# A change to a kernel

A Trainium2 kernel in Tile. Each change is traced through the code before it is run; then its result is given, and at the end why.

## The inputs

From the reference program:

~~~python
kernel_name = 'mk_seq_preln_d1_jaxref_r4_40e712'
~~~

The reference program's inputs, by name, type and shape:

~~~text
L0_attn_x: float32 [8, 512, 256]
L0_attn_ln1_w: float32 [256]
L0_attn_ln1_b: float32 [256]
L0_attn_q_w: float32 [64, 256]
L0_attn_q_b: float32 [64]
L0_attn_k_w: float32 [64, 256]
L0_attn_k_b: float32 [64]
L0_attn_v_w: float32 [256, 256]
L0_attn_v_b: float32 [256]
L0_attn_o_w: float32 [256, 256]
L0_attn_o_b: float32 [256]
L0_attn_ln2_w: float32 [256]
L0_attn_ln2_b: float32 [256]
L0_attn_f1_w: float32 [1024, 256]
L0_attn_f1_b: float32 [1024]
L0_attn_f2_w: float32 [256, 1024]
L0_attn_f2_b: float32 [256]
L0_ffn_W_fc: float32 [1024, 256]
L0_ffn_ln_w: float32 [1024]
L0_ffn_ln_b: float32 [1024]
L0_ffn_W_proj: float32 [256, 1024]
~~~

## The kernel

This version passes the check below.

~~~python
from contextlib import ExitStack
import concourse.bass as bass
import concourse.tile as tile
from concourse import mybir
from concourse.masks import make_identity
from concourse._compat import with_exitstack
F32 = mybir.dt.float32
F32R = mybir.dt.float32r
AF = mybir.ActivationFunctionType
ALU = mybir.AluOpType
AX = mybir.AxisListType
P = 128
S = 512
NT = S // P
D = 256
ND = D // P
F = 64
H = 1024
NH = H // P
EPS_LN = 1e-5
EPS_ATTN = 1e-6
EPS_Q = 1e-6
ZB = 4
YB = 4
W = dict(load=-17, A=-9.0, norm=-1.5, zT1=0.4, res=4.0, qk=1.0, v0=1.5, v1=2.1, bias0=4.9, bias1=5.6,
         sc=3.2, scd=0.4, av=5.1, avd=0.5, f1z0=-1.2, f1z1=-0.7, dn1=1.4, f1r0=6.8, f1r1=7.2, f1e0=0.1, f1e1=0.2,
         F2=10.2, f2z0=-1.2, f2z1=-0.8, dn2=1.4, f2r0=7.8, f2r1=8.2, f2e0=1.0, f2e1=1.2, f2o=1.4,
         vo=1.2, ld1=1.0, p1=1.1, p1o=3.0, p2=-3.0, p2o=-2.5)
@with_exitstack
def block_kernel(ctx, tc, x, ln1_w, ln1_b, qT, q_b, kT, k_b, v_w, v_b, oT, o_b, ln2_w, ln2_b,
                 f1T, f1_b, f2T, f2_b, fcT, lnf_w, lnf_b, prT, out):
    nc = tc.nc
    NS = x.shape[0] // S
    PS = bass.MemoryType.PSUM
    cp = ctx.enter_context(tc.tile_pool(name="const", bufs=1))
    wk = ctx.enter_context(tc.tile_pool(name="work", bufs=1))
    pp = ctx.enter_context(tc.tile_pool(name="psum", bufs=1, space=PS))
    def wtile(shape, tag, bufs, dtype=F32):
        return wk.tile(shape, dtype, name=tag, tag=tag, bufs=bufs)
    def ps_m(shape, name):
        return pp.tile(shape, F32, name=name, tag="m", bufs=2)
    def ps_fc():
        return pp.tile([P, S], F32, name="fc", tag="fc", bufs=2)
    def ps_prep(shape, name):
        return pp.tile(shape, F32, name=name, tag="acc2", bufs=2)
    def ps_acc(i):
        return pp.tile([P, 2, D], F32, name=f"acc{i}", tag=f"acc{i}", bufs=2)
    ident = cp.tile([P, P], F32, name="ident")
    make_identity(nc, ident)
    ones = cp.tile([P, P], F32, name="ones")
    nc.vector.memset(ones, 1.0)
    mask = cp.tile([P, P], F32, name="mask")
    nc.gpsimd.memset(mask, 1.0)
    nc.gpsimd.affine_select(out=mask, in_=mask, compare_op=ALU.is_ge, fill=0.0, base=0,
                            pattern=[[1, P]], channel_multiplier=-1)
    mhalf = cp.tile([P, NT], F32, name="mhalf")
    nc.vector.memset(mhalf, -0.5)
    def split(dst_hi, dst_lo, src):
        nc.scalar.activation(dst_hi, src, AF.Copy)
        nc.vector.tensor_tensor(dst_lo, src, dst_hi.bitcast(F32), ALU.subtract)
    def load_x(s):
        xt = wtile([P, NT, D], "x", 5)
        nc.sync.dma_start(out=xt, in_=x[s * S:(s + 1) * S, :].rearrange("(t p) d -> p t d", p=P))
        return xt
    def cols(src, n, name):
        t = cp.tile([P, n], F32, name=name)
        nc.sync.dma_start(out=t, in_=src.rearrange("(c p) -> p c", p=P))
        return t
    def bcast(src, name):
        t = cp.tile([P, D], F32, name=name)
        nc.sync.dma_start(out=t, in_=src.partition_broadcast(P))
        return t
    pre = {0: load_x(0)}
    qk_raw = wtile([P, ND, P], "y", YB)
    nc.sync.dma_start(out=qk_raw[:, :, 0:F], in_=qT.rearrange("(c p) f -> p c f", p=P))
    nc.sync.dma_start(out=qk_raw[:, :, F:P], in_=kT.rearrange("(c p) f -> p c f", p=P))
    l1w = cols(ln1_w, ND, "l1w")
    l1b = cols(ln1_b, ND, "l1b")
    vbc = cols(v_b, ND, "vbc")
    qkb = cp.tile([P, 1], F32, name="qkb")
    nc.sync.dma_start(out=qkb[0:F, :], in_=q_b[:, None])
    nc.sync.dma_start(out=qkb[F:P, :], in_=k_b[:, None])
    v_raw = wtile([P, ND, D], "y", YB)
    nc.sync.dma_start(out=v_raw, in_=v_w.rearrange("(c p) d -> p c d", p=P))
    o_raw = wtile([P, ND, D], "y", YB)
    nc.sync.dma_start(out=o_raw, in_=oT.rearrange("(c p) e -> p c e", p=P))
    ob = bcast(o_b, "ob")
    f2b = bcast(f2_b, "f2b")
    pre[1] = load_x(1)
    qk_hi = cp.tile([P, ND, P], F32R, name="qk_hi")
    qk_lo = cp.tile([P, ND, P], F32R, name="qk_lo")
    vo_hi = cp.tile([P, ND, D], F32R, name="vo_hi")
    vo_lo = cp.tile([P, ND, D], F32R, name="vo_lo")
    one_row = cp.tile([P, P], F32R, name="one_row")
    bvo = cp.tile([P, D], F32R, name="bvo")
    def split_scaled(dst_hi, dst_lo, src, w):
        nc.scalar.activation(dst_hi, src, AF.Copy, scale=w)
        nc.vector.scalar_tensor_tensor(dst_lo, src, w, dst_hi.bitcast(F32), ALU.mult, ALU.subtract)
    def prep_qk():
        pb = ps_m([P, 1], "pb")
        for d in range(ND):
            nc.tensor.matmul(pb, qk_raw[:, d, :], l1b[:, d:d + 1], start=(d == 0), stop=(d == ND - 1))
        nc.vector.tensor_tensor(qkb, pb, qkb, ALU.add)
        for d in range(ND):
            split_scaled(qk_hi[:, d, :], qk_lo[:, d, :], qk_raw[:, d, :], l1w[:, d:d + 1])
    def prep_vo():
        vo = wtile([P, ND, D], "y", YB)
        pv = ps_prep([P, ND, D], "pv")
        for d in range(ND):
            for m in range(ND):
                nc.tensor.matmul(pv[:, d, :], v_raw[:, m, d * P:(d + 1) * P], o_raw[:, m, :],
                                 start=(m == 0), stop=(m == ND - 1))
        nc.vector.tensor_copy(vo, pv)
        for d in range(ND):
            split_scaled(vo_hi[:, d, :], vo_lo[:, d, :], vo[:, d, :], l1w[:, d:d + 1])
        rep = wtile([P, 2, ND, P], "ysq", 3)
        for d in range(ND):
            nc.vector.tensor_scalar(rep[:, 0, d, :], ones, l1b[:, d:d + 1], None, ALU.mult)
            nc.vector.tensor_scalar(rep[:, 1, d, :], ones, vbc[:, d:d + 1], None, ALU.mult)
        pbv = ps_prep([P, D], "pbv")
        for d in range(ND):
            nc.tensor.matmul(pbv, rep[:, 0, d, :], vo[:, d, :], start=(d == 0), stop=False)
        for m in range(ND):
            nc.tensor.matmul(pbv, rep[:, 1, m, :], o_raw[:, m, :], start=False, stop=(m == ND - 1))
        nc.vector.memset(one_row.bitcast(F32), 0.0)
        nc.vector.memset(one_row[0:1, :].bitcast(F32), 1.0)
        nc.vector.memset(one_row[32:33, :].bitcast(F32), 1.0)
        nc.vector.memset(bvo.bitcast(F32), 0.0)
        nc.vector.tensor_copy(bvo[0:1, :], pbv[0:1, :])
        bh = wtile([P, D], "bh", 1, F32R)
        nc.vector.tensor_copy(bh[32:33, :], pbv[32:33, :])
        nc.vector.tensor_tensor(bvo[32:33, :], pbv[32:33, :], bh[32:33, :].bitcast(F32), ALU.subtract)
    f1_hi = cp.tile([P, ND, H], F32R, name="f1_hi")
    f1_lo = cp.tile([P, ND, H], F32R, name="f1_lo")
    f2_hi = cp.tile([P, NH, D], F32R, name="f2_hi")
    f2_lo = cp.tile([P, NH, D], F32R, name="f2_lo")
    fcq = cp.tile([P, ND, H], F32R, name="fcq")
    prq = cp.tile([P, NH, D], F32R, name="prq")
    ub = cp.tile([P, D], F32, name="ub")
    cb = cp.tile([P, D], F32, name="cb")
    b1 = cp.tile([P, NH], F32, name="b1")
    l2w = cols(ln2_w, ND, "l2w")
    l2b = cols(ln2_b, ND, "l2b")
    nc.sync.dma_start(out=b1, in_=f1_b.rearrange("(c p) -> p c", p=P))
    lfw = cols(lnf_w, NH, "lfw")
    lfb = cols(lnf_b, NH, "lfb")
    def load_halves(srcs):
        raws = []
        for i, src in enumerate(srcs):
            raw = wtile([P, S], ("yh", "yl")[i % 2], 5)
            nc.sync.dma_start(out=raw, in_=src)
            raws.append(raw)
        return raws
    def halves_in(w):
        v = w.rearrange("(c p) h -> p c h", p=P)
        return [v[:, d, i * S:(i + 1) * S] for d in range(ND) for i in range(H // S)]
    def halves_out(w):
        v = w.rearrange("(c p) d -> p c d", p=P)
        return [v[:, 2 * i:2 * i + 2, :] for i in range(NH // 2)]
    def flat(w):
        v = w.rearrange("p a b -> p (a b)")
        return [v[:, i * S:(i + 1) * S] for i in range(v.shape[1] // S)]
    raws = {}
    def load_f1():
        raws["f1"] = load_halves(halves_in(f1T))
        raws["f2"] = load_halves(halves_out(f2T))
    def prep_f1():
        for i, raw in enumerate(raws["f1"]):
            split_scaled(flat(f1_hi)[i], flat(f1_lo)[i], raw, l2w[:, i // 2:i // 2 + 1])
        pb = ps_prep([P, NH], "pb1")
        for c in range(NH):
            for d in range(ND):
                raw = raws["f1"][2 * d + c * P // S]
                o = c * P % S
                nc.tensor.matmul(pb[:, c:c + 1], raw[:, o:o + P], l2b[:, d:d + 1],
                                 start=(d == 0), stop=(d == ND - 1))
        nc.vector.tensor_tensor(b1, pb, b1, ALU.add)
    def prep_f1_out():
        for i, raw in enumerate(raws["f2"]):
            split(flat(f2_hi)[i], flat(f2_lo)[i], raw)
    def ternary(dst, srcs, n):
        raws = load_halves(srcs)
        part = wtile([P, 4], "part", 2)
        for i, raw in enumerate(raws):
            ab = wtile([P, S], "y", YB)
            nc.scalar.activation(ab, raw, AF.Abs, accum_out=part[:, i:i + 1])
        pg = ps_prep([P, 4], "pg")
        nc.tensor.matmul(pg, ones, part, start=True, stop=True)
        thr = wtile([P, 3], "thr", 2)
        nc.vector.tensor_reduce(thr[:, 0:1], pg, AX.X, ALU.add)
        nc.vector.tensor_scalar(thr[:, 1:2], thr[:, 0:1], 0.5 / n, 0.5 * EPS_Q, ALU.mult, ALU.add)
        nc.vector.tensor_scalar(thr[:, 2:3], thr[:, 1:2], -1.0, None, ALU.mult)
        for i, raw in enumerate(raws):
            neg = wtile([P, S], "y", YB)
            nc.gpsimd.tensor_scalar(neg, raw, thr[:, 2:3], 1.0, ALU.is_lt, ALU.mult)
            nc.vector.scalar_tensor_tensor(flat(dst)[i], raw, thr[:, 1:2], neg, ALU.is_gt, ALU.subtract)
    def prep_f2():
        ternary(fcq, halves_in(fcT), float(H * D))
    def prep_f2_out():
        ternary(prq, halves_out(prT), float(H * D))
        rep = wtile([P, NH, P], "ysq", 3)
        nc.vector.tensor_copy(rep[:, :, 0:F], lfw[:, :, None].to_broadcast([P, NH, F]))
        nc.vector.tensor_copy(rep[:, :, F:P], lfb[:, :, None].to_broadcast([P, NH, F]))
        pu = ps_prep([P, D], "pu")
        for c in range(NH):
            nc.tensor.matmul(pu, rep[:, c, :], prq[:, c, :].bitcast(F32), start=(c == 0), stop=(c == NH - 1))
        uc = wtile([P, D], "bh", 1)
        nc.vector.tensor_copy(uc, pu)
        for row, dst in ((0, ub), (F, cb)):
            pr = ps_prep([P, D], "pr")
            nc.tensor.matmul(pr, ones[row:row + 1, :], uc[row:row + 1, :], start=True, stop=True)
            nc.vector.tensor_copy(dst, pr)
    steps = []
    def at(time, fn, *args):
        steps.append((time, len(steps), fn, args))
    class Seq:
        pass
    def stats_tile(g, src, t):
        nc.vector.bn_stats(g.st[:, t, :], src[:, t, :])
        nc.vector.bn_aggr(g.mv[:, t, :], g.st[:, t, :])
    def stats_begin(g):
        g.st = wtile([P, NT, 6], "st", 4)
        g.mv = wtile([P, NT, 2], "mv", 6)
        g.ve = wtile([P, NT], "ve", 4)
        g.r = wtile([P, NT], "r", 6)
    def stats_rsqrt(g, sl):
        nc.gpsimd.tensor_scalar(g.ve[:, sl], g.mv[:, sl, 1], EPS_LN, 1.0, ALU.add, ALU.mult)
        nc.gpsimd.tensor_tensor(g.r[:, sl], g.ve[:, sl], mhalf[:, sl], ALU.pow)
    def zT_begin(g):
        g.zh = wtile([P, ND, S], "zT_hi", ZB, F32R)
        g.zl = wtile([P, ND, S], "zT_lo", ZB, F32R)
    def zT_half(g, src, q):
        pt = ps_m([P, ND, 2, P], "pt")
        for i in range(2):
            t = 2 * q + i
            zn = wtile([P, D], "zn", 4)
            nc.vector.tensor_scalar(zn, src[:, t, :], g.mv[:, t, 0:1], g.r[:, t:t + 1], ALU.subtract, ALU.mult)
            for d in range(ND):
                nc.tensor.transpose(pt[:, d, i, :], zn[:, d * P:(d + 1) * P], ident)
        sl = slice(q * 2 * P, (q + 1) * 2 * P)
        split(g.zh[:, :, sl], g.zl[:, :, sl], pt.rearrange("p d i t -> p d (i t)"))
    def a_load(g):
        g.x = wtile([P, NT, D], "x", 5)
        nc.sync.dma_start(out=g.x, in_=x[g.s * S:(g.s + 1) * S, :].rearrange("(t p) d -> p t d", p=P))
    def a_norm(g):
        stats_begin(g)
        for t in range(NT):
            stats_tile(g, g.x, t)
        nc.gpsimd.tensor_scalar(g.ve, g.mv[:, :, 1], 1.0 + EPS_LN, EPS_LN * EPS_LN, ALU.mult, ALU.add)
        nc.gpsimd.tensor_tensor(g.r, g.ve, mhalf, ALU.pow)
    def a_zT(g, q):
        if q == 0:
            zT_begin(g)
        zT_half(g, g.x, q)
    def a_res(g):
        ve = wtile([P, NT], "ve", 4)
        r = wtile([P, NT], "r", 6)
        nm = wtile([P, NT], "nm", 2)
        nc.gpsimd.tensor_scalar(ve, g.mv[:, :, 1], EPS_LN, 1.0, ALU.add, ALU.mult)
        nc.gpsimd.tensor_tensor(r, ve, mhalf, ALU.pow)
        nc.gpsimd.tensor_scalar(nm, g.mv[:, :, 0], -1.0, 0.0, ALU.mult, ALU.add)
        g.xl = wtile([P, NT, D], "xl", 2)
        for t in range(NT):
            nc.gpsimd.tensor_scalar(g.xl[:, t, :], g.x[:, t, :], nm[:, t:t + 1], r[:, t:t + 1], ALU.add, ALU.mult)
    def a_bias(g, q):
        sl = slice(2 * q, 2 * q + 2)
        nc.gpsimd.tensor_tensor(g.xl[:, sl, :], g.xl[:, sl, :], ob[:, None, :].to_broadcast([P, 2, D]), ALU.add)
        nc.gpsimd.tensor_tensor(g.x[:, sl, :], g.x[:, sl, :], f2b[:, None, :].to_broadcast([P, 2, D]), ALU.add)
    def a_qk(g):
        pq = ps_m([P, S], "pq")
        mms = []
        for d in range(ND):
            mms += [(qk_hi[:, d, :], g.zh[:, d, :]), (qk_lo[:, d, :], g.zh[:, d, :]), (qk_hi[:, d, :], g.zl[:, d, :])]
        for i, (a, b) in enumerate(mms):
            nc.tensor.matmul(pq, a, b, start=(i == 0), stop=(i == len(mms) - 1))
        e = wtile([P, S], "e", 1)
        rl = wtile([P, S], "rl", 1)
        nc.scalar.activation(e, pq, AF.Exp, bias=qkb)
        nc.scalar.activation(rl, pq, AF.Relu, bias=qkb)
        nc.vector.scalar_tensor_tensor(rl, e, 1.0, rl, ALU.min, ALU.add)
        fh = wtile([P, S], "fh", 1, F32R)
        fl = wtile([P, S], "fl", 1, F32R)
        split(fh, fl, rl)
        g.m1 = wtile([P, S], "m1", 1, F32R)
        g.m2 = wtile([P, S], "m2", 1, F32R)
        g.kk = wtile([P, S], "kk", 1, F32R)
        for dst, src in ((g.m1[0:F, :], fh[0:F, :]), (g.m1[F:P, :], fh[0:F, :]), (g.kk[0:F, :], fh[F:P, :]),
                         (g.kk[F:P, :], fl[F:P, :]), (g.m2[0:F, :], fl[0:F, :]), (g.m2[F:P, :], fl[0:F, :])):
            nc.sync.dma_start(out=dst.bitcast(F32), in_=src.bitcast(F32))
    def a_v(g, q):
        if q == 0:
            g.vh = wtile([P, NT, D + 2], "vh", 1, F32R)
            g.vl = wtile([P, NT, D + 2], "vl", 1, F32R)
            nc.vector.memset(g.vh[:, :, D:D + 1].bitcast(F32), 1.0)
            nc.vector.memset(g.vh[:, :, D + 1:D + 2].bitcast(F32), 0.0)
            nc.vector.memset(g.vl[:, :, D:D + 2].bitcast(F32), 0.0)
        pv = ps_m([P, 2, D], "pvv")
        for i in range(2):
            tsl = slice((2 * q + i) * P, (2 * q + i + 1) * P)
            mms = [(one_row, bvo)]
            for d in range(ND):
                mms += [(g.zh[:, d, tsl], vo_hi[:, d, :]), (g.zh[:, d, tsl], vo_lo[:, d, :]),
                        (g.zl[:, d, tsl], vo_hi[:, d, :])]
            for j, (a, b) in enumerate(mms):
                nc.tensor.matmul(pv[:, i, :], a, b, start=(j == 0), stop=(j == len(mms) - 1))
        split(g.vh[:, 2 * q:2 * q + 2, 0:D], g.vl[:, 2 * q:2 * q + 2, 0:D], pv)
    def a_score(g, j):
        if j == 0:
            g.dg = wtile([P, NT, P], "dg", 1)
            g.dh = wtile([P, NT, P], "dh", 1, F32R)
            g.dl = wtile([P, NT, P], "dl", 1, F32R)
            g.ah, g.al = [], []
        i0 = min(j, NT - 2)
        n = (NT - i0) * P
        sc = ps_m([P, S], "sc")
        kj = g.kk[:, j * P:(j + 1) * P]
        nc.tensor.matmul(sc[:, :n], kj, g.m1[:, i0 * P:], start=True, stop=False)
        nc.tensor.matmul(sc[:, :n], kj, g.m2[:, i0 * P:], start=False, stop=True)
        o = (j - i0) * P
        nc.vector.tensor_tensor(g.dg[:, j, :], sc[:, o:o + P], mask, ALU.mult)
        if j < NT - 1:
            w = n - P
            hi = wtile([P, w], f"ah{j}", 1, F32R)
            lo = wtile([P, w], f"al{j}", 1, F32R)
            split(hi, lo, sc[:, P:n])
            g.ah.append(hi)
            g.al.append(lo)
        else:
            split(g.dh, g.dl, g.dg)
    def a_av(g, t):
        if t == 0:
            stats_begin(g)
        av = ps_m([P, D + 2], "av")
        mms = []
        for j in range(t + 1):
            if j == t:
                a_h, a_l = g.dh[:, t, :], g.dl[:, t, :]
            else:
                sl = slice((t - j - 1) * P, (t - j) * P)
                a_h, a_l = g.ah[j][:, sl], g.al[j][:, sl]
            mms += [(a_h, g.vh[:, j, :]), (a_h, g.vl[:, j, :]), (a_l, g.vh[:, j, :])]
        for i, (a, b) in enumerate(mms):
            nc.tensor.matmul(av, a, b, start=(i == 0), stop=(i == len(mms) - 1))
        den = wtile([P, 2], "den", 4)
        nc.vector.tensor_scalar(den[:, 0:1], av[:, D:D + 1], EPS_ATTN, None, ALU.add)
        nc.vector.reciprocal(den[:, 1:2], den[:, 0:1])
        nc.vector.scalar_tensor_tensor(g.xl[:, t, :], av[:, 0:D], den[:, 1:2], g.xl[:, t, :], ALU.mult, ALU.add)
        stats_tile(g, g.xl, t)
        if t % 2:
            stats_rsqrt(g, slice(t - 1, t + 1))
    def accumulate(accs, c, pairs):
        for t in range(NT):
            dst = accs[t // 2][:, t % 2, :]
            tsl = slice(t * P, (t + 1) * P)
            for i, (a, b) in enumerate(pairs):
                nc.tensor.matmul(dst, a[:, tsl], b, start=(c == 0 and i == 0 and t % 2 == 0),
                                 stop=(c == NH - 1 and i == len(pairs) - 1), skip_group_check=True)
    def f1_zT(g, q):
        if q == 0:
            zT_begin(g)
        zT_half(g, g.xl, q)
    def f1_up(g, c):
        if c == 0:
            g.accs = [ps_acc(1) for _ in range(NT // 2)]
        csl = slice(c * P, (c + 1) * P)
        ph = ps_fc()
        mms = []
        for d in range(ND):
            mms += [(f1_hi[:, d, csl], g.zh[:, d, :]), (f1_lo[:, d, csl], g.zh[:, d, :]),
                    (f1_hi[:, d, csl], g.zl[:, d, :])]
        for i, (a, b) in enumerate(mms):
            nc.tensor.matmul(ph, a, b, start=(i == 0), stop=(i == len(mms) - 1))
        y = wtile([P, S], "y", YB)
        nc.scalar.activation(y, ph, AF.Gelu, bias=b1[:, c:c + 1])
        g.yh[c] = wtile([P, S], "yh", 5, F32R)
        g.yl[c] = wtile([P, S], "yl", 5, F32R)
        split(g.yh[c], g.yl[c], y)
    def f1_res(g, q):
        sl = slice(2 * q, 2 * q + 2)
        nc.gpsimd.tensor_tensor(g.x[:, sl, :], g.x[:, sl, :], g.xl[:, sl, :], ALU.add)
    def f1_down(g, c):
        accumulate(g.accs, c, [(g.yh[c], f2_hi[:, c, :]), (g.yh[c], f2_lo[:, c, :]), (g.yl[c], f2_hi[:, c, :])])
    def f1_end(g, q):
        if q == 0:
            stats_begin(g)
        nc.vector.tensor_tensor(g.x[:, 2 * q:2 * q + 2, :], g.accs[q], g.x[:, 2 * q:2 * q + 2, :], ALU.add)
        for t in (2 * q, 2 * q + 1):
            stats_tile(g, g.x, t)
        stats_rsqrt(g, slice(2 * q, 2 * q + 2))
    def f2_zT(g, q):
        if q == 0:
            zT_begin(g)
        zT_half(g, g.x, q)
        g.zh2, g.zl2 = g.zh, g.zl
    def f2_res(g, q):
        sl = slice(2 * q, 2 * q + 2)
        nc.gpsimd.tensor_tensor(g.x[:, sl, :], g.x[:, sl, :], cb[:, None, :].to_broadcast([P, 2, D]), ALU.add)
    def f2_up(g, c):
        if c == 0:
            g.acc2 = [ps_acc(2) for _ in range(NT // 2)]
        csl = slice(c * P, (c + 1) * P)
        ph = ps_fc()
        mms = []
        for d in range(ND):
            mms += [(fcq[:, d, csl], g.zh2[:, d, :]), (fcq[:, d, csl], g.zl2[:, d, :])]
        for i, (a, b) in enumerate(mms):
            nc.tensor.matmul(ph, a, b, start=(i == 0), stop=(i == len(mms) - 1))
        ysq = wtile([P, 2, S], "ysq", 3)
        y = ysq[:, 0, :]
        nc.scalar.activation(y, ph, AF.Gelu)
        nc.scalar.activation(ysq[:, 1, :], y, AF.Square)
        g.yh2[c] = wtile([P, S], "yh", 5, F32R)
        g.yl2[c] = wtile([P, S], "yl", 5, F32R)
        split_scaled(g.yh2[c], g.yl2[c], y, lfw[:, c:c + 1])
        if c == 0:
            g.s12 = ysq
        else:
            new = wtile([P, 2, S], "s12", 1) if c == 1 else g.s12
            if g.s == NS - 1:
                nc.vector.tensor_tensor(new[:, 0, :], g.s12[:, 0, :], ysq[:, 0, :], ALU.add)
                nc.gpsimd.tensor_tensor(new[:, 1, :], g.s12[:, 1, :], ysq[:, 1, :], ALU.add)
            else:
                nc.gpsimd.tensor_tensor(new, g.s12, ysq, ALU.add)
            g.s12 = new
    def f2_down(g, c):
        accumulate(g.acc2, c, [(g.yh2[c], prq[:, c, :]), (g.yl2[c], prq[:, c, :])])
    def f2_end(g, q):
        if q == 0:
            g.red = wtile([P, NT, 2], "red", 2)
        pt = ps_m([P, 2, 2, P], "pst")
        for i in range(2):
            tsl = slice((2 * q + i) * P, (2 * q + i + 1) * P)
            for k in range(2):
                nc.tensor.transpose(pt[:, i, k, :], g.s12[:, k, tsl], ident)
        nc.vector.tensor_reduce(g.red[:, 2 * q:2 * q + 2, :], pt, AX.X, ALU.add)
    def f2_out(g):
        sm = wtile([P, 4, NT], "sm", 2)
        m, v, rs, nmr = (sm[:, i, :] for i in range(4))
        nc.gpsimd.tensor_scalar(m, g.red[:, :, 0], 1.0 / H, 0.0, ALU.mult, ALU.add)
        nc.gpsimd.tensor_tensor(nmr, m, m, ALU.mult)
        nc.gpsimd.tensor_scalar(v, g.red[:, :, 1], 1.0 / H, EPS_LN, ALU.mult, ALU.add)
        nc.gpsimd.tensor_tensor(v, v, nmr, ALU.subtract)
        nc.gpsimd.tensor_scalar(v, v, EPS_LN, 3.0e38, ALU.max, ALU.min)
        nc.gpsimd.tensor_tensor(rs, v, mhalf, ALU.pow)
        nc.gpsimd.tensor_tensor(nmr, m, rs, ALU.mult)
        nc.gpsimd.tensor_scalar(nmr, nmr, -1.0, 0.0, ALU.mult, ALU.add)
        for t in range(NT):
            nc.vector.scalar_tensor_tensor(g.x[:, t, :], g.acc2[t // 2][:, t % 2, :], rs[:, t:t + 1], g.x[:, t, :],
                                           ALU.mult, ALU.add)
        for t in range(NT):
            nc.vector.scalar_tensor_tensor(g.x[:, t, :], ub, nmr[:, t:t + 1], g.x[:, t, :], ALU.mult, ALU.add)
        nc.sync.dma_start(out=out[g.s * S:(g.s + 1) * S, :].rearrange("(t p) d -> p t d", p=P), in_=g.x)
    for s in range(NS):
        g = Seq()
        g.s = s
        g.yh, g.yl, g.yh2, g.yl2 = {}, {}, {}, {}
        T = 8 * s
        if s in pre:
            g.x = pre[s]
        else:
            at(T + W["load"], a_load, g)
        A = T + W["A"]
        at(A + W["norm"], a_norm, g)
        at(A, a_zT, g, 0)
        at(A + W["zT1"], a_zT, g, 1)
        at(A + W["res"], a_res, g)
        at(A + W["qk"], a_qk, g)
        at(A + W["v0"], a_v, g, 0)
        at(A + W["v1"], a_v, g, 1)
        at(A + W["bias0"], a_bias, g, 0)
        at(A + W["bias1"], a_bias, g, 1)
        for j in range(NT):
            at(A + W["sc"] + W["scd"] * j, a_score, g, j)
        for t in range(NT):
            at(A + W["av"] + W["avd"] * t, a_av, g, t)
        at(T + W["f1z0"], f1_zT, g, 0)
        at(T + W["f1z1"], f1_zT, g, 1)
        for c in range(NH):
            at(T + c, f1_up, g, c)
            at(T + c + W["dn1"], f1_down, g, c)
        at(T + W["f1r0"], f1_res, g, 0)
        at(T + W["f1r1"], f1_res, g, 1)
        at(T + 7 + W["dn1"] + W["f1e0"], f1_end, g, 0)
        at(T + 7 + W["dn1"] + W["f1e1"], f1_end, g, 1)
        G = T + W["F2"]
        at(G + W["f2z0"], f2_zT, g, 0)
        at(G + W["f2z1"], f2_zT, g, 1)
        for c in range(NH):
            at(G + c, f2_up, g, c)
            at(G + c + W["dn2"], f2_down, g, c)
        at(G + W["f2r0"], f2_res, g, 0)
        at(G + W["f2r1"], f2_res, g, 1)
        at(G + 7 + W["dn2"] + W["f2e0"], f2_end, g, 0)
        at(G + 7 + W["dn2"] + W["f2e1"], f2_end, g, 1)
        at(G + 7 + W["dn2"] + W["f2o"], f2_out, g)
    A = W["A"]
    at(-30, prep_qk)
    at(A + W["vo"], prep_vo)
    at(A + W["ld1"], load_f1)
    at(A + W["p1"], prep_f1)
    at(A + W["p1o"], prep_f1_out)
    at(W["p2"], prep_f2)
    at(W["p2o"], prep_f2_out)
    for _, _, fn, args in sorted(steps, key=lambda e: e[:2]):
        fn(*args)
_OUT_SHAPE = (8, 512, 256)
def kernel(**inputs):
    import numpy as np
    import concourse.bacc as bacc
    from concourse.bass_utils import run_bass_kernel_spmd
    a = {k: np.asarray(v) for k, v in inputs.items()}
    at = lambda k: np.ascontiguousarray(a["L0_attn_" + k])
    tr = lambda v: np.ascontiguousarray(v.T)
    arrays = {
        "x": at("x").reshape(-1, D),
        "ln1_w": at("ln1_w"), "ln1_b": at("ln1_b"),
        "qT": tr(a["L0_attn_q_w"]), "q_b": at("q_b"),
        "kT": tr(a["L0_attn_k_w"]), "k_b": at("k_b"),
        "v_w": at("v_w"), "v_b": at("v_b"),
        "oT": tr(a["L0_attn_o_w"]), "o_b": at("o_b"),
        "ln2_w": at("ln2_w"), "ln2_b": at("ln2_b"),
        "f1T": tr(a["L0_attn_f1_w"]), "f1_b": at("f1_b"),
        "f2T": tr(a["L0_attn_f2_w"]), "f2_b": at("f2_b"),
        "fcT": tr(a["L0_ffn_W_fc"]),
        "lnf_w": np.ascontiguousarray(a["L0_ffn_ln_w"]), "lnf_b": np.ascontiguousarray(a["L0_ffn_ln_b"]),
        "prT": tr(a["L0_ffn_W_proj"]),
    }
    nc = bacc.Bacc("TRN2", target_bir_lowering=False, num_devices=1)
    args = [nc.dram_tensor(f"in_{k}", v.shape, mybir.dt.from_np(v.dtype), kind="ExternalInput").ap()
            for k, v in arrays.items()]
    o = nc.dram_tensor("out", (_OUT_SHAPE[0] * _OUT_SHAPE[1], D), F32, kind="ExternalOutput").ap()
    with tile.TileContext(nc) as tc:
        block_kernel(tc, *args, o)
    r = run_bass_kernel_spmd(nc, [{f"in_{k}": v for k, v in arrays.items()}], core_ids=[0])
    return r.results[0]["out"].reshape(_OUT_SHAPE)
~~~

## The check

Each version is built for the chip and then run in the instruction-level simulator with its race detector on. The run must end, and the outputs must be finite and agree with the reference within bounds. A version can fail by a data race, a semaphore race, a deadlock, NaN or inf, wrong values, a read of memory that it has not written, or a refusal by the build. The simulator fills memory that was never written with NaN and refuses most reads of bytes that still belong to an earlier tile. Tile gives a tile its slot at its first write; tiles of one tag take their slots in the order in which the code first writes them, while other ready work may be reordered; a deadlock over slots is found when the kernel is built.

## Change 1, to the kernel above

~~~diff
--- before.py
+++ after.py
@@ -22,10 +22,10 @@
 EPS_Q = 1e-6
 ZB = 4
 YB = 4
-W = dict(load=-17, A=-9.0, norm=-1.5, zT1=0.4, res=4.0, qk=1.0, v0=1.5, v1=2.1, bias0=4.9, bias1=5.6,
-         sc=3.2, scd=0.4, av=5.1, avd=0.5, f1z0=-1.2, f1z1=-0.7, dn1=1.4, f1r0=6.8, f1r1=7.2, f1e0=0.1, f1e1=0.2,
-         F2=10.2, f2z0=-1.2, f2z1=-0.8, dn2=1.4, f2r0=7.8, f2r1=8.2, f2e0=1.0, f2e1=1.2, f2o=1.4,
-         vo=1.2, ld1=1.0, p1=1.1, p1o=3.0, p2=-3.0, p2o=-2.5)
+W = dict(load=-18.23, A=-8.91, norm=-1.5, zT1=0.67, res=4.12, qk=0.9, v0=1.78, v1=2.08, bias0=4.9, bias1=5.25, sc=3.41,
+         scd=0.02, av=5.3, avd=0.53, f1z0=-1.2, f1z1=-0.64, dn1=1.38, f1r0=-1.5, f1r1=-0.9, f1e0=-0.1,
+         f1e1=0.0, F2=9.5, f2z0=-1.1, f2z1=-0.8, dn2=1.61, f2r0=0.2, f2r1=0.5, f2e0=0.8, f2e1=1.0, f2o=1.2,
+         vo=1.15, ld1=-0.01, p1=1.13, p1o=4.12, p2=-4.61, p2o=-2.0, F2l0=6.0, F2l1=9.5)
 @with_exitstack
 def block_kernel(ctx, tc, x, ln1_w, ln1_b, qT, q_b, kT, k_b, v_w, v_b, oT, o_b, ln2_w, ln2_b,
                  f1T, f1_b, f2T, f2_b, fcT, lnf_w, lnf_b, prT, out):
@@ -177,7 +177,9 @@
         nc.vector.tensor_tensor(b1, pb, b1, ALU.add)
     def prep_f1_out():
         for i, raw in enumerate(raws["f2"]):
-            split(flat(f2_hi)[i], flat(f2_lo)[i], raw)
+            hi, lo = flat(f2_hi)[i], flat(f2_lo)[i]
+            nc.scalar.activation(hi, raw, AF.Copy)
+            nc.gpsimd.tensor_tensor(lo, raw, hi.bitcast(F32), ALU.subtract)
     def ternary(dst, srcs, n):
         raws = load_halves(srcs)
         part = wtile([P, 4], "part", 2)
@@ -215,50 +217,55 @@
         steps.append((time, len(steps), fn, args))
     class Seq:
         pass
-    def stats_tile(g, src, t):
-        nc.vector.bn_stats(g.st[:, t, :], src[:, t, :])
-        nc.vector.bn_aggr(g.mv[:, t, :], g.st[:, t, :])
-    def stats_begin(g):
-        g.st = wtile([P, NT, 6], "st", 4)
-        g.mv = wtile([P, NT, 2], "mv", 6)
-        g.ve = wtile([P, NT], "ve", 4)
-        g.r = wtile([P, NT], "r", 6)
-    def stats_rsqrt(g, sl):
-        nc.gpsimd.tensor_scalar(g.ve[:, sl], g.mv[:, sl, 1], EPS_LN, 1.0, ALU.add, ALU.mult)
-        nc.gpsimd.tensor_tensor(g.r[:, sl], g.ve[:, sl], mhalf[:, sl], ALU.pow)
-    def zT_begin(g):
-        g.zh = wtile([P, ND, S], "zT_hi", ZB, F32R)
-        g.zl = wtile([P, ND, S], "zT_lo", ZB, F32R)
-    def zT_half(g, src, q):
-        pt = ps_m([P, ND, 2, P], "pt")
-        for i in range(2):
-            t = 2 * q + i
-            zn = wtile([P, D], "zn", 4)
-            nc.vector.tensor_scalar(zn, src[:, t, :], g.mv[:, t, 0:1], g.r[:, t:t + 1], ALU.subtract, ALU.mult)
-            for d in range(ND):
-                nc.tensor.transpose(pt[:, d, i, :], zn[:, d * P:(d + 1) * P], ident)
-        sl = slice(q * 2 * P, (q + 1) * 2 * P)
-        split(g.zh[:, :, sl], g.zl[:, :, sl], pt.rearrange("p d i t -> p d (i t)"))
+    class Stats:
+        def __init__(self, src):
+            self.src = src
+            self.st = wtile([P, NT, 6], "st", 4)
+            self.mv = wtile([P, NT, 2], "mv", 6)
+            self.ve = wtile([P, NT], "ve", 4)
+            self.r = wtile([P, NT], "r", 6)
+        def tile(self, t):
+            nc.vector.bn_stats(self.st[:, t, :], self.src[:, t, :])
+            nc.vector.bn_aggr(self.mv[:, t, :], self.st[:, t, :])
+        def rsqrt(self, sl):
+            nc.gpsimd.tensor_scalar(self.ve[:, sl], self.mv[:, sl, 1], EPS_LN, 1.0, ALU.add, ALU.mult)
+            nc.gpsimd.tensor_tensor(self.r[:, sl], self.ve[:, sl], mhalf[:, sl], ALU.pow)
+    class Trans:
+        def __init__(self, t0, n):
+            self.t0 = t0
+            self.hi = wtile([P, ND, n * P], "zT_hi", ZB, F32R)
+            self.lo = wtile([P, ND, n * P], "zT_lo", ZB, F32R)
+        def pair(self, ln, q):
+            pt = ps_m([P, ND, 2, P], "pt")
+            for i in range(2):
+                t = 2 * q + i
+                zn = wtile([P, D], "zn", 4)
+                nc.vector.tensor_scalar(zn, ln.src[:, t, :], ln.mv[:, t, 0:1], ln.r[:, t:t + 1],
+                                        ALU.subtract, ALU.mult)
+                for d in range(ND):
+                    nc.tensor.transpose(pt[:, d, i, :], zn[:, d * P:(d + 1) * P], ident)
+            o = (2 * q - self.t0) * P
+            split(self.hi[:, :, o:o + 2 * P], self.lo[:, :, o:o + 2 * P], pt.rearrange("p d i t -> p d (i t)"))
     def a_load(g):
         g.x = wtile([P, NT, D], "x", 5)
         nc.sync.dma_start(out=g.x, in_=x[g.s * S:(g.s + 1) * S, :].rearrange("(t p) d -> p t d", p=P))
     def a_norm(g):
-        stats_begin(g)
+        g.ln1 = Stats(g.x)
         for t in range(NT):
-            stats_tile(g, g.x, t)
-        nc.gpsimd.tensor_scalar(g.ve, g.mv[:, :, 1], 1.0 + EPS_LN, EPS_LN * EPS_LN, ALU.mult, ALU.add)
-        nc.gpsimd.tensor_tensor(g.r, g.ve, mhalf, ALU.pow)
+            g.ln1.tile(t)
+        nc.gpsimd.tensor_scalar(g.ln1.ve, g.ln1.mv[:, :, 1], 1.0 + EPS_LN, EPS_LN * EPS_LN, ALU.mult, ALU.add)
+        nc.gpsimd.tensor_tensor(g.ln1.r, g.ln1.ve, mhalf, ALU.pow)
     def a_zT(g, q):
         if q == 0:
-            zT_begin(g)
-        zT_half(g, g.x, q)
+            g.z = Trans(0, NT)
+        g.z.pair(g.ln1, q)
     def a_res(g):
         ve = wtile([P, NT], "ve", 4)
         r = wtile([P, NT], "r", 6)
         nm = wtile([P, NT], "nm", 2)
-        nc.gpsimd.tensor_scalar(ve, g.mv[:, :, 1], EPS_LN, 1.0, ALU.add, ALU.mult)
+        nc.gpsimd.tensor_scalar(ve, g.ln1.mv[:, :, 1], EPS_LN, 1.0, ALU.add, ALU.mult)
         nc.gpsimd.tensor_tensor(r, ve, mhalf, ALU.pow)
-        nc.gpsimd.tensor_scalar(nm, g.mv[:, :, 0], -1.0, 0.0, ALU.mult, ALU.add)
+        nc.gpsimd.tensor_scalar(nm, g.ln1.mv[:, :, 0], -1.0, 0.0, ALU.mult, ALU.add)
         g.xl = wtile([P, NT, D], "xl", 2)
         for t in range(NT):
             nc.gpsimd.tensor_scalar(g.xl[:, t, :], g.x[:, t, :], nm[:, t:t + 1], r[:, t:t + 1], ALU.add, ALU.mult)
@@ -270,7 +277,7 @@
         pq = ps_m([P, S], "pq")
         mms = []
         for d in range(ND):
-            mms += [(qk_hi[:, d, :], g.zh[:, d, :]), (qk_lo[:, d, :], g.zh[:, d, :]), (qk_hi[:, d, :], g.zl[:, d, :])]
+            mms += [(qk_hi[:, d, :], g.z.hi[:, d, :]), (qk_lo[:, d, :], g.z.hi[:, d, :]), (qk_hi[:, d, :], g.z.lo[:, d, :])]
         for i, (a, b) in enumerate(mms):
             nc.tensor.matmul(pq, a, b, start=(i == 0), stop=(i == len(mms) - 1))
         e = wtile([P, S], "e", 1)
@@ -299,8 +306,8 @@
             tsl = slice((2 * q + i) * P, (2 * q + i + 1) * P)
             mms = [(one_row, bvo)]
             for d in range(ND):
-                mms += [(g.zh[:, d, tsl], vo_hi[:, d, :]), (g.zh[:, d, tsl], vo_lo[:, d, :]),
-                        (g.zl[:, d, tsl], vo_hi[:, d, :])]
+                mms += [(g.z.hi[:, d, tsl], vo_hi[:, d, :]), (g.z.hi[:, d, tsl], vo_lo[:, d, :]),
+                        (g.z.lo[:, d, tsl], vo_hi[:, d, :])]
             for j, (a, b) in enumerate(mms):
                 nc.tensor.matmul(pv[:, i, :], a, b, start=(j == 0), stop=(j == len(mms) - 1))
         split(g.vh[:, 2 * q:2 * q + 2, 0:D], g.vl[:, 2 * q:2 * q + 2, 0:D], pv)
@@ -329,7 +336,7 @@
             split(g.dh, g.dl, g.dg)
     def a_av(g, t):
         if t == 0:
-            stats_begin(g)
+            g.ln2 = Stats(g.xl)
         av = ps_m([P, D + 2], "av")
         mms = []
         for j in range(t + 1):
@@ -345,115 +352,128 @@
         nc.vector.tensor_scalar(den[:, 0:1], av[:, D:D + 1], EPS_ATTN, None, ALU.add)
         nc.vector.reciprocal(den[:, 1:2], den[:, 0:1])
         nc.vector.scalar_tensor_tensor(g.xl[:, t, :], av[:, 0:D], den[:, 1:2], g.xl[:, t, :], ALU.mult, ALU.add)
-        stats_tile(g, g.xl, t)
+        g.ln2.tile(t)
         if t % 2:
-            stats_rsqrt(g, slice(t - 1, t + 1))
-    def accumulate(accs, c, pairs):
-        for t in range(NT):
-            dst = accs[t // 2][:, t % 2, :]
+            g.ln2.rsqrt(slice(t - 1, t + 1))
+    class Group:
+        def __init__(self, g, t0, n):
+            self.g, self.t0, self.n = g, t0, n
+            self.tiles = range(t0, t0 + n)
+            self.pairs = range(t0 // 2, (t0 + n) // 2)
+            self.yh, self.yl = {}, {}
+    def accumulate(u, c, pairs):
+        for t in range(u.n):
+            dst = u.accs[t // 2][:, t % 2, :]
             tsl = slice(t * P, (t + 1) * P)
             for i, (a, b) in enumerate(pairs):
                 nc.tensor.matmul(dst, a[:, tsl], b, start=(c == 0 and i == 0 and t % 2 == 0),
                                  stop=(c == NH - 1 and i == len(pairs) - 1), skip_group_check=True)
-    def f1_zT(g, q):
-        if q == 0:
-            zT_begin(g)
-        zT_half(g, g.xl, q)
-    def f1_up(g, c):
+    def f1_zT(u, q):
+        if q == u.pairs[0]:
+            u.z = Trans(u.t0, u.n)
+        u.z.pair(u.g.ln2, q)
+    def f1_up(u, c):
         if c == 0:
-            g.accs = [ps_acc(1) for _ in range(NT // 2)]
+            u.accs = [ps_acc(1) for _ in u.pairs]
+        n = u.n * P
         csl = slice(c * P, (c + 1) * P)
-        ph = ps_fc()
+        ph = ps_fc()[:, :n]
         mms = []
         for d in range(ND):
-            mms += [(f1_hi[:, d, csl], g.zh[:, d, :]), (f1_lo[:, d, csl], g.zh[:, d, :]),
-                    (f1_hi[:, d, csl], g.zl[:, d, :])]
+            mms += [(f1_hi[:, d, csl], u.z.hi[:, d, :]), (f1_lo[:, d, csl], u.z.hi[:, d, :]),
+                    (f1_hi[:, d, csl], u.z.lo[:, d, :])]
         for i, (a, b) in enumerate(mms):
             nc.tensor.matmul(ph, a, b, start=(i == 0), stop=(i == len(mms) - 1))
-        y = wtile([P, S], "y", YB)
+        y = wtile([P, n], "y", YB)
         nc.scalar.activation(y, ph, AF.Gelu, bias=b1[:, c:c + 1])
-        g.yh[c] = wtile([P, S], "yh", 5, F32R)
-        g.yl[c] = wtile([P, S], "yl", 5, F32R)
-        split(g.yh[c], g.yl[c], y)
+        u.yh[c] = wtile([P, n], "yh", 5, F32R)
+        u.yl[c] = wtile([P, n], "yl", 5, F32R)
+        split(u.yh[c], u.yl[c], y)
+    def f1_down(u, c):
+        yh, yl = u.yh.pop(c), u.yl.pop(c)
+        accumulate(u, c, [(yh, f2_hi[:, c, :]), (yh, f2_lo[:, c, :]), (yl, f2_hi[:, c, :])])
     def f1_res(g, q):
         sl = slice(2 * q, 2 * q + 2)
         nc.gpsimd.tensor_tensor(g.x[:, sl, :], g.x[:, sl, :], g.xl[:, sl, :], ALU.add)
-    def f1_down(g, c):
-        accumulate(g.accs, c, [(g.yh[c], f2_hi[:, c, :]), (g.yh[c], f2_lo[:, c, :]), (g.yl[c], f2_hi[:, c, :])])
-    def f1_end(g, q):
+    def f1_end(u, q):
+        g = u.g
         if q == 0:
-            stats_begin(g)
-        nc.vector.tensor_tensor(g.x[:, 2 * q:2 * q + 2, :], g.accs[q], g.x[:, 2 * q:2 * q + 2, :], ALU.add)
+            g.ln3 = Stats(g.x)
+        sl = slice(2 * q, 2 * q + 2)
+        nc.vector.tensor_tensor(g.x[:, sl, :], u.accs[q - u.pairs[0]], g.x[:, sl, :], ALU.add)
         for t in (2 * q, 2 * q + 1):
-            stats_tile(g, g.x, t)
-        stats_rsqrt(g, slice(2 * q, 2 * q + 2))
-    def f2_zT(g, q):
-        if q == 0:
-            zT_begin(g)
-        zT_half(g, g.x, q)
-        g.zh2, g.zl2 = g.zh, g.zl
+            g.ln3.tile(t)
+        g.ln3.rsqrt(sl)
+    def f2_zT(u, q):
+        if q == u.pairs[0]:
+            u.z = Trans(u.t0, u.n)
+        u.z.pair(u.g.ln3, q)
     def f2_res(g, q):
         sl = slice(2 * q, 2 * q + 2)
         nc.gpsimd.tensor_tensor(g.x[:, sl, :], g.x[:, sl, :], cb[:, None, :].to_broadcast([P, 2, D]), ALU.add)
-    def f2_up(g, c):
+    def f2_up(u, c):
         if c == 0:
-            g.acc2 = [ps_acc(2) for _ in range(NT // 2)]
+            u.accs = [ps_acc(2) for _ in u.pairs]
+        n = u.n * P
         csl = slice(c * P, (c + 1) * P)
-        ph = ps_fc()
+        ph = ps_fc()[:, :n]
         mms = []
         for d in range(ND):
-            mms += [(fcq[:, d, csl], g.zh2[:, d, :]), (fcq[:, d, csl], g.zl2[:, d, :])]
+            mms += [(fcq[:, d, csl], u.z.hi[:, d, :]), (fcq[:, d, csl], u.z.lo[:, d, :])]
         for i, (a, b) in enumerate(mms):
             nc.tensor.matmul(ph, a, b, start=(i == 0), stop=(i == len(mms) - 1))
-        ysq = wtile([P, 2, S], "ysq", 3)
+        ysq = wtile([P, 2, n], "ysq", 3)
         y = ysq[:, 0, :]
         nc.scalar.activation(y, ph, AF.Gelu)
         nc.scalar.activation(ysq[:, 1, :], y, AF.Square)
-        g.yh2[c] = wtile([P, S], "yh", 5, F32R)
-        g.yl2[c] = wtile([P, S], "yl", 5, F32R)
-        split_scaled(g.yh2[c], g.yl2[c], y, lfw[:, c:c + 1])
+        u.yh[c] = wtile([P, n], "yh", 5, F32R)
+        u.yl[c] = wtile([P, n], "yl", 5, F32R)
+        split_scaled(u.yh[c], u.yl[c], y, lfw[:, c:c + 1])
         if c == 0:
-            g.s12 = ysq
+            u.s12 = ysq
         else:
-            new = wtile([P, 2, S], "s12", 1) if c == 1 else g.s12
-            if g.s == NS - 1:
-                nc.vector.tensor_tensor(new[:, 0, :], g.s12[:, 0, :], ysq[:, 0, :], ALU.add)
-                nc.gpsimd.tensor_tensor(new[:, 1, :], g.s12[:, 1, :], ysq[:, 1, :], ALU.add)
+            new = wtile([P, 2, n], "s12", 1) if c == 1 else u.s12
+            if u.g.s == NS - 1:
+                nc.vector.tensor_tensor(new[:, 0, :], u.s12[:, 0, :], ysq[:, 0, :], ALU.add)
+                nc.gpsimd.tensor_tensor(new[:, 1, :], u.s12[:, 1, :], ysq[:, 1, :], ALU.add)
             else:
-                nc.gpsimd.tensor_tensor(new, g.s12, ysq, ALU.add)
-            g.s12 = new
-    def f2_down(g, c):
-        accumulate(g.acc2, c, [(g.yh2[c], prq[:, c, :]), (g.yl2[c], prq[:, c, :])])
-    def f2_end(g, q):
-        if q == 0:
-            g.red = wtile([P, NT, 2], "red", 2)
+                nc.gpsimd.tensor_tensor(new, u.s12, ysq, ALU.add)
+            u.s12 = new
+    def f2_down(u, c):
+        yh, yl = u.yh.pop(c), u.yl.pop(c)
+        accumulate(u, c, [(yh, prq[:, c, :]), (yl, prq[:, c, :])])
+    def f2_end(u, q):
+        if q == u.pairs[0]:
+            u.red = wtile([P, NT, 2], "red", 2)
         pt = ps_m([P, 2, 2, P], "pst")
         for i in range(2):
-            tsl = slice((2 * q + i) * P, (2 * q + i + 1) * P)
+            o = (2 * q + i - u.t0) * P
             for k in range(2):
-                nc.tensor.transpose(pt[:, i, k, :], g.s12[:, k, tsl], ident)
-        nc.vector.tensor_reduce(g.red[:, 2 * q:2 * q + 2, :], pt, AX.X, ALU.add)
-    def f2_out(g):
+                nc.tensor.transpose(pt[:, i, k, :], u.s12[:, k, o:o + P], ident)
+        nc.vector.tensor_reduce(u.red[:, 2 * q:2 * q + 2, :], pt, AX.X, ALU.add)
+    def f2_out(u):
+        g = u.g
+        sl = slice(u.t0, u.t0 + u.n)
         sm = wtile([P, 4, NT], "sm", 2)
-        m, v, rs, nmr = (sm[:, i, :] for i in range(4))
-        nc.gpsimd.tensor_scalar(m, g.red[:, :, 0], 1.0 / H, 0.0, ALU.mult, ALU.add)
+        m, v, rs, nmr = (sm[:, i, sl] for i in range(4))
+        nc.gpsimd.tensor_scalar(m, u.red[:, sl, 0], 1.0 / H, 0.0, ALU.mult, ALU.add)
         nc.gpsimd.tensor_tensor(nmr, m, m, ALU.mult)
-        nc.gpsimd.tensor_scalar(v, g.red[:, :, 1], 1.0 / H, EPS_LN, ALU.mult, ALU.add)
+        nc.gpsimd.tensor_scalar(v, u.red[:, sl, 1], 1.0 / H, EPS_LN, ALU.mult, ALU.add)
         nc.gpsimd.tensor_tensor(v, v, nmr, ALU.subtract)
         nc.gpsimd.tensor_scalar(v, v, EPS_LN, 3.0e38, ALU.max, ALU.min)
-        nc.gpsimd.tensor_tensor(rs, v, mhalf, ALU.pow)
+        nc.gpsimd.tensor_tensor(rs, v, mhalf[:, sl], ALU.pow)
         nc.gpsimd.tensor_tensor(nmr, m, rs, ALU.mult)
         nc.gpsimd.tensor_scalar(nmr, nmr, -1.0, 0.0, ALU.mult, ALU.add)
-        for t in range(NT):
-            nc.vector.scalar_tensor_tensor(g.x[:, t, :], g.acc2[t // 2][:, t % 2, :], rs[:, t:t + 1], g.x[:, t, :],
-                                           ALU.mult, ALU.add)
-        for t in range(NT):
-            nc.vector.scalar_tensor_tensor(g.x[:, t, :], ub, nmr[:, t:t + 1], g.x[:, t, :], ALU.mult, ALU.add)
-        nc.sync.dma_start(out=out[g.s * S:(g.s + 1) * S, :].rearrange("(t p) d -> p t d", p=P), in_=g.x)
+        for t in u.tiles:
+            nc.vector.scalar_tensor_tensor(g.x[:, t, :], u.accs[(t - u.t0) // 2][:, t % 2, :], sm[:, 2, t:t + 1],
+                                           g.x[:, t, :], ALU.mult, ALU.add)
+        for t in u.tiles:
+            nc.vector.scalar_tensor_tensor(g.x[:, t, :], ub, sm[:, 3, t:t + 1], g.x[:, t, :], ALU.mult, ALU.add)
+        r0 = g.s * S + u.t0 * P
+        nc.sync.dma_start(out=out[r0:r0 + u.n * P, :].rearrange("(t p) d -> p t d", p=P), in_=g.x[:, sl, :])
     for s in range(NS):
         g = Seq()
         g.s = s
-        g.yh, g.yl, g.yh2, g.yl2 = {}, {}, {}, {}
         T = 8 * s
         if s in pre:
             g.x = pre[s]
@@ -473,26 +493,31 @@
             at(A + W["sc"] + W["scd"] * j, a_score, g, j)
         for t in range(NT):
             at(A + W["av"] + W["avd"] * t, a_av, g, t)
-        at(T + W["f1z0"], f1_zT, g, 0)
-        at(T + W["f1z1"], f1_zT, g, 1)
-        for c in range(NH):
-            at(T + c, f1_up, g, c)
-            at(T + c + W["dn1"], f1_down, g, c)
-        at(T + W["f1r0"], f1_res, g, 0)
-        at(T + W["f1r1"], f1_res, g, 1)
-        at(T + 7 + W["dn1"] + W["f1e0"], f1_end, g, 0)
-        at(T + 7 + W["dn1"] + W["f1e1"], f1_end, g, 1)
-        G = T + W["F2"]
-        at(G + W["f2z0"], f2_zT, g, 0)
-        at(G + W["f2z1"], f2_zT, g, 1)
-        for c in range(NH):
-            at(G + c, f2_up, g, c)
-            at(G + c + W["dn2"], f2_down, g, c)
-        at(G + W["f2r0"], f2_res, g, 0)
-        at(G + W["f2r1"], f2_res, g, 1)
-        at(G + 7 + W["dn2"] + W["f2e0"], f2_end, g, 0)
-        at(G + 7 + W["dn2"] + W["f2e1"], f2_end, g, 1)
-        at(G + 7 + W["dn2"] + W["f2o"], f2_out, g)
+        n1 = NT // 2 if s in (0, NS - 1) else NT
+        n2 = NT // 2 if s == NS - 1 else NT
+        for k in range(NT // n1):
+            u = Group(g, k * n1, n1)
+            d = n1 / NT
+            T1 = T + 8 * k * d
+            for i, q in enumerate(u.pairs):
+                at(T1 + (W["f1z0"], W["f1z1"])[i], f1_zT, u, q)
+                at(T1 + 8 * d + (W["f1r0"], W["f1r1"])[i], f1_res, g, q)
+                at(T1 + (7 + W["dn1"]) * d + (W["f1e0"], W["f1e1"])[i], f1_end, u, q)
+            for c in range(NH):
+                at(T1 + c * d, f1_up, u, c)
+                at(T1 + (c + W["dn1"]) * d, f1_down, u, c)
+        for k in range(NT // n2):
+            u = Group(g, k * n2, n2)
+            d = n2 / NT
+            G = T + (W["F2"] if n2 == NT else W["F2l0"] if k == 0 else W["F2l1"])
+            for i, q in enumerate(u.pairs):
+                at(G + (W["f2z0"], W["f2z1"])[i], f2_zT, u, q)
+                at(G + 8 * d + (W["f2r0"], W["f2r1"])[i], f2_res, g, q)
+                at(G + (7 + W["dn2"]) * d + (W["f2e0"], W["f2e1"])[i], f2_end, u, q)
+            for c in range(NH):
+                at(G + c * d, f2_up, u, c)
+                at(G + (c + W["dn2"]) * d, f2_down, u, c)
+            at(G + (7 + W["dn2"]) * d + W["f2o"], f2_out, u)
     A = W["A"]
     at(-30, prep_qk)
     at(A + W["vo"], prep_vo)
~~~

### Trace

1. The hunks in diff order:
   - `W` gets new times, among them `f1e0=-0.1`, `f1e1=0.0`, `F2=9.5`, `F2l0=6.0`, `F2l1=9.5`.
   - `prep_f1_out` moves the low-part subtract to `nc.gpsimd`.
   - `Stats` and `Trans` replace the helpers; their tags st, mv, ve, r, zT_hi and zT_lo keep their bufs.
   - `a_qk`, `a_v` and `a_av` read `g.z` and `g.ln2`.
   - `Group` splits f1 and f2 into units of 2 or 4 row tiles (tags acc1, acc2, fc, y, yh, yl, ysq, s12, red, sm).
   - `f2_out` stores only its own rows.
   - The driver splits f1 for s=0 and s=7, and f2 for s=7. It also places `at(...)` for the ends before the `f1_down` and `f2_down` loops.

2. Is the GpSimd subtract legal? `raw` and `hi` are SBUF tiles, and so is `lo`. The Trainium skill's GPSIMD page bars only PSUM here. `hi` is written by the activation directly above. This closes.

3. Do the attention moves keep writers before readers? Relative to A: `a_zT` is at 0 and 0.67, `a_qk` at 0.9, `a_v` at 1.78 and 2.08, scores at 3.41 to 3.47, `a_res` at 4.12, `a_bias` at 4.9 and 5.25, `a_av` at 5.3 to 6.89. `xl` is written by `a_res`, then biased, then summed. `prep_vo` is at -7.76, ahead of the first `a_v` at -7.13. `load_f1` at -8.92 precedes `prep_f1` at -7.78 and `prep_f1_out` at -4.79; `prep_f2` is at -4.61 and `prep_f2_out` at -2.0. This closes in order.

4. Do the indices in `Trans`, `Group` and `f2_out` hold for a half unit? With t0=2, n=2: `pairs` is range(1, 2), `q`=1, so o=(2-2)*128=0, inside the 256 columns. `accs[q - u.pairs[0]]` is `accs[0]`. `red[:, sl, 0]` with sl=2:4 covers what `f2_end` wrote. `sm[:, 2, t:t+1]` at t=2,3 is written by `rs`, a slice over 2:4. The `f2_out` rows begin at s*512+256. This closes.

5. Is `f1_end` issued after the last `f1_down`? For s=1, d=1, T=8: `f1_down` c=7 sits at 8+8.38=16.38. `f1_end` q=0 sits at 16.38-0.1=16.28, ahead of it. `f1_end` q=1 sits at 16.38+0.0, a tie, and `sorted(steps, key=lambda e: e[:2])` breaks ties by index; `f1_end` was appended before the `for c` loop, so it goes first. For s=0, k=0, d=0.5: 4.09 against 4.19. So `nc.vector.tensor_tensor(g.x..., u.accs[...], ...)` reads the sums without chunk 7, one eighth of the hidden units, and the c=7 matmuls follow the read. The ordering is defined, so it is not a race: the values are finite and short. This would show only in a run that ends.

6. Does f2 of the other sequences keep order? For s=0, G=9.5: `f2_zT` at 8.4 and 8.7 follows `f1_end` at 8.09. The last `f2_down` is at 18.11, `f2_end` at 18.91 and 19.11, `f2_out` at 19.31. The next sequence's first `f2_down` at 19.11 precedes that `f2_out`, so its acc2 slot waits. Nothing that s=0 still needs depends on a tile held only by s=1 there: s=0's ups ended at 16.5, so its yh and ysq tiles were allocated earlier. The transposes can be ordered as ready work. This closes.

7. Do s=6 and s=7 overlap in f2 now? s=6 has T=48, G=57.5: `f2_up` c at 57.5+c (c=5 at 62.5, c=6 at 63.5, c=7 at 64.5), last `f2_down` at 66.11, `f2_end` at 66.91 and 67.11, `f2_out` at 67.31. s=7 has T=56, and `F2l0` gives its k=0 unit G=62.0, d=0.5: `f2_up` c at 62+0.5c. So the first half of s=7 starts while s=6 still has three chunks to go.

8. Can tag s12 serve both? It has bufs=1: `wtile([P, 2, n], "s12", 1) if c == 1`. The s=6 tile is last read by `f2_end` of s=6, after the add of its c=7. The s=7 k=0 unit first writes its own s12 tile at c=1, time 62.5. That write must wait until the s=6 tile is released, which needs `ysq` of s=6 c=6 and c=7.

9. Do those two get ysq slots? The tag has bufs=3. Order of first writes, ties going to the smaller index (s=6 first): s6c4 at 61.5, s7c0 at 62.0, s6c5 and then s7c1 at 62.5, s7c2 at 63.0, s6c6 and then s7c3 at 63.5. The earlier s=6 tiles and s6c5 are freed once their adds into the s=6 s12 are done. The tile s7c0 is `u.s12` until the c=1 add reads it, and that add writes the blocked s12. The tile s7c1 is also an input of that add. The tile s7c2 is read by the c=2 add, which accumulates into the same s12 tile. So all three ysq slots are held by s7c0, s7c1 and s7c2 when s6c6 comes.

10. Can any reordering break this? First writes within a tag keep code order, so s6c6 cannot overtake s7c1 or s7c2. The cycle is: s6c6 needs a ysq slot; the slots need the s7 adds; those need the s12 slot; that needs `f2_end` of s=6; that needs the c=6 add of s=6. No member can go first.

11. Is there independent evidence on other tags? acc2 has bufs=2 and both tiles belong to s=6 until `f2_out` at 67.31, while s=7 k=0 wants one at 62+0.805. Its yh tiles c=0 to c=4 would take all five yh slots before s6c7 at 64.5, whose `f2_down` is needed for that `f2_out`. This is a second cycle of the same kind.

12. Weighing: the early `f1_end` of step 5 is certain to give wrong numbers, but only if the kernel runs. The slot cycle of steps 8 to 10 follows from code order and bufs alone, and it is met while the kernel is being built. The forecast is a deadlock over slots, with s12 and ysq between sequences 6 and 7.

Verdict before the run: it deadlocks (chance of passing: 2 in 100).

### Result

The version deadlocked.

~~~text
DeadlockException: Deadlock detected!
Tile acc2_5634 (needed by I-5709, InstMatmult from kernel.py::369) is waiting for a slot of tag 'acc2' (without tag= or offset=, a tile's tag is its name) of pool 'psum' (bufs=2); all of that tag's slots are held by acc2_5279, acc2_5280.
Tile s12_5700 (needed by I-5701, InstTensorTensor from kernel.py::437) is waiting for a slot of tag 's12' (without tag= or offset=, a tile's tag is its name) of pool 'work' (bufs=1); all of that tag's slots are held by s12_5353.
Tile ysq_5763 (needed by I-5764, InstActivation from kernel.py::427) is waiting for a slot of tag 'ysq' (without tag= or offset=, a tile's tag is its name) of pool 'work' (bufs=3); all of that tag's slots are held by ysq_5640, ysq_5693, ysq_5731.
Tile fc_5808 (needed by I-5809, InstMatmult from kernel.py::424) is waiting for a slot of tag 'fc' (without tag= or offset=, a tile's tag is its name) of pool 'psum' (bufs=2); all of that tag's slots are held by fc_5758, fc_5784.
If the tiles on a line above must be live at the same time, raise bufs= for their tag or give some of them another tag.
  line 557, in kernel: with tile.TileContext(nc) as tc:
~~~

## Trying a fix

Steps 8 to 11 found it: `acc2_5279`, `acc2_5280` and `s12_5353` are held by s=6; `ysq_5640`, `ysq_5693` and `ysq_5731` are s=7 chunks 0 to 2, and `ysq_5763` is s=6 chunk 6. `F2l0` and `F2l1` must move later. Step 5's early `f1_end` is mended through `f1e0` and `f1e1`.

~~~diff
--- before.py
+++ after.py
@@ -24,7 +24,7 @@
 YB = 4
 W = dict(load=-18.23, A=-8.91, norm=-1.5, zT1=0.67, res=4.12, qk=0.9, v0=1.78, v1=2.08, bias0=4.9, bias1=5.25, sc=3.41,
-         scd=0.02, av=5.3, avd=0.53, f1z0=-1.2, f1z1=-0.64, dn1=1.38, f1r0=-1.5, f1r1=-0.9, f1e0=-0.1,
-         f1e1=0.0, F2=9.5, f2z0=-1.1, f2z1=-0.8, dn2=1.61, f2r0=0.2, f2r1=0.5, f2e0=0.8, f2e1=1.0, f2o=1.2,
-         vo=1.15, ld1=-0.01, p1=1.13, p1o=4.12, p2=-4.61, p2o=-2.0, F2l0=6.0, F2l1=9.5)
+         scd=0.02, av=5.3, avd=0.53, f1z0=-1.2, f1z1=-0.64, dn1=1.38, f1r0=-1.5, f1r1=-0.9, f1e0=0.01,
+         f1e1=0.02, F2=9.5, f2z0=-1.1, f2z1=-0.8, dn2=1.61, f2r0=0.2, f2r1=0.5, f2e0=0.8, f2e1=1.0, f2o=1.2,
+         vo=1.15, ld1=-0.01, p1=1.13, p1o=4.12, p2=-4.61, p2o=-2.0, F2l0=10.5, F2l1=14.5)
 @with_exitstack
 def block_kernel(ctx, tc, x, ln1_w, ln1_b, qT, q_b, kT, k_b, v_w, v_b, oT, o_b, ln2_w, ln2_b,
~~~

The first s=7 half now starts f2 at 66.5, after the last s=6 chunk at 64.5 and its down at 66.11; the second half starts at 70.5. `f1_end` falls at T+8.39 and T+8.40, after the last down at T+8.38 and before the readers `f2_zT` at T+8.4 and T+8.7. The narrow 0.01 gaps are the main new risk, but the first pair is ordered strictly. Waits on `s12` and `acc2` no longer feed back into s=6, so a pass is likely. Chance of passing: 90 in 100.

The patched version passed the check.

The pass confirms that the patched times cure the slot cycles for the check; the patched version was not run on a chip. The three lines were not tested apart. The halves stay, but more order is added than needed: f2 of s=7 starts at 66.5, later than the 66.2 before the change, so the overlap with s=6's `f2_up` is lost. Another slot for `s12` alone would leave the second cycle, of `acc2` and `yh`, and `acc2` has no room to grow: the tags `m`, `fc`, `acc1` and `acc2`, with two slots of one bank each, already fill the eight PSUM banks.

## Why change 1 failed

From the code and the message: a tag's first writes follow code order, and a slot returns only after its tile's last access, read or write. The tiles that hold all of a tag's slots must therefore not all wait on a tile queued behind them in that tag. In the earlier passing kernel the f2 spacing of 8 per sequence put each sequence's first `f2_up` one unit after the previous one's last.

On a chip. The build stops while the instructions are being ordered, so no program exists and nothing reaches a chip.

The trace in hindsight. The forecast before the run of change 1 was right. Steps 7 to 10 decided it, and the message's s12 and ysq lines bear them out; its acc2 line bears out the acc2 wait of step 11.

Step 6 holds as well: s=1's first `f2_down` at 19.11 comes after s=0's last at 18.11, so its acc2 wait is safe. The `f2_end` transposes still due for s=0 may go as ready work, and the patched version keeps these times.

Step 5's early `f1_end` would read short sums, but the build stopped first, so no run showed them. In the patched version both ends come after the last `f1_down`.

To carry over. When a schedule change lets one sequence start a stage before the previous one has finished it, list for each shared tag the holders at that time and the code order of their first writes. Check that, where a tag's slots are all held, not every one of them waits, directly or through the slots of another tag, on a tile queued behind them.
